# A change to a kernel

A Trainium2 kernel in Tile for eight cores. Each change is traced through the code before it is run; then its result is given, and at the end why.

## The inputs

From the reference program:

~~~python
kernel_name = 'mk_macaron_d1_jaxref_r8_ae27de'
~~~

The reference program's inputs, by name, type and shape, before any split over the cores:

~~~text
L0_attn_hidden_states: bfloat16 [4, 256, 512]
L0_attn_Wqkv: bfloat16 [512, 544]
L0_attn_Wo: bfloat16 [512, 512]
L0_ffn_router_w: bfloat16 [512, 16]
L0_ffn_router_b: bfloat16 [16]
L0_ffn_router_bias: bfloat16 [16]
L0_ffn_ew1: bfloat16 [16, 512, 128]
L0_ffn_eb1: bfloat16 [16, 128]
L0_ffn_ew2: bfloat16 [16, 512, 128]
L0_ffn_eb2: bfloat16 [16, 128]
L0_ffn_ew3: bfloat16 [16, 128, 512]
L0_ffn_eb3: bfloat16 [16, 512]
L0_ffn_sw1: bfloat16 [512, 256]
L0_ffn_sb1: bfloat16 [256]
L0_ffn_sw2: bfloat16 [512, 256]
L0_ffn_sb2: bfloat16 [256]
L0_ffn_sw3: bfloat16 [256, 512]
L0_ffn_sb3: bfloat16 [512]
~~~

## The kernel

This version passes the check below.

~~~python
import numpy as np
import concourse.bass as bass
from concourse import mybir
from concourse.libnrt import PhysicalAddress, logical_to_physical_core_id
from concourse.kernels.custom_comms.operand import get_peer_info
from contextlib import ExitStack
BF = mybir.dt.bfloat16
F32 = mybir.dt.float32
I32 = mybir.dt.int32
ACT = mybir.ActivationFunctionType
ALU = mybir.AluOpType
AX = mybir.AxisListType
ENG = mybir.EngineType
NEG = -1.0e30
QMAX = 3.25
KMAX = 0.5625
OKMIN = 128
NS = 5
WHY = "values are built in 0..31 by the kernel from clamped counts"
def input_shard_spec():
    return {"L0_attn_hidden_states": (("core_a", "core_b"), None, None)}
def _bf(a):
    import ml_dtypes
    return np.asarray(a, dtype=np.float32).astype(ml_dtypes.bfloat16)
def _consts():
    slopes = (2.0 ** -0.25) ** np.arange(1, 33, dtype=np.float64)
    n = np.arange(128)
    qc = np.zeros((2, 8, 128), np.float32)
    kc = np.zeros((2, 2, 128), np.float32)
    for g in range(4):
        b = 32 * g
        for c in range(8):
            s = np.float32(slopes[c * 4 + g])
            hi = np.float32(_bf(s)); mid = np.float32(_bf(s - hi)); lo = np.float32(_bf(s - hi - mid))
            qc[0, c, b + 16], qc[0, c, b + 17], qc[0, c, b + 18] = hi, mid, lo
            qc[1, c, b + 19] = -hi
        for r in range(2):
            kc[r, 0, b + 16:b + 19] = 1.0
            kc[r, 1, b + 16:b + 19] = r
            kc[r, 1, b + 19] = 1.0
    krows = np.stack([2 * n, np.ones(128)]).astype(np.float32)
    small = np.zeros((8, 896), np.float32)
    for c4 in range(4):
        for q in range(2):
            small[2 * c4 + q, 0:128] = qc[q, c4]
            small[2 * c4 + q, 128:256] = qc[q, 4 + c4]
            small[2 * c4 + q, 256 + 128 * c4:384 + 128 * c4] = (np.ones(128), n + np.where(n < 64, 63, 127))[q]
    small[0:2, 768:896] = krows
    ident = np.eye(128, dtype=np.float32)
    clip = np.zeros((2, 128, 2, 64), np.float32)
    add = np.full((2, 128, 4, 64), NEG, np.float32)
    j = np.arange(64)
    for r in range(2):
        own = j[:, None] <= j[None, :]
        oth = (j[:, None] <= j[None, :]) if r == 1 else (j[:, None] < j[None, :])
        clip[r, :, 0] = np.concatenate([own, oth])
        clip[r, :, 1] = np.concatenate([oth, own])
        for col, (first, isown) in enumerate(((0, 1), (0, 0), (64, 0), (64, 1))):
            kp = 2 * (first + j) + (r if isown else 1 - r)
            add[r, :, col, :] = np.where(kp[None, :] <= 2 * n[:, None] + r, 0.0, NEG)
    neg = np.where(clip[:, :, 0] > 0, 0.0, NEG)
    masks = np.concatenate([clip.reshape(2, 128, 128), add.reshape(2, 128, 256), neg], axis=2).reshape(256, 448)
    lim = np.zeros((128, 32), np.float32)
    d = n % 32 < 16
    lim[:, 0] = np.where(d, QMAX, 1000.0)
    lim[:, 1] = lim[:, 0]
    lim[:, 2] = np.where(d, KMAX, 1000.0)
    lim[:, 4] = d
    lim[:, 5] = ~d
    lim[:, 8:24] = np.arange(16)
    lim[:, 24] = n
    low4 = np.concatenate([np.tile(np.arange(16), (128, 1)), np.full((128, 8), 15)], 1).astype(np.int32)
    shared = np.zeros((128, 4), np.float32)
    shared[32:36] = np.eye(4)
    cst = np.concatenate([low4, lim.view(np.int32), _bf(ident).view(np.int32), _bf(shared).view(np.int32)], 1)
    return dict(cst=cst, small=_bf(small), kc=_bf(kc.reshape(4, 128)), masks=_bf(masks))
def _peer(arm, base, r):
    pa = PhysicalAddress.from_phys(logical_to_physical_core_id(base + r, arm.node_id_4), node_id=arm.node_id_4)
    return pa, _route(get_peer_info(arm.pa, pa))
def _route(pi):
    return dict(pid=pi.peer_pid, routing_id=pi.peer_routing_id, dma_engine_mask=pi.peer_dma_mask)
def kernel(tc, ins, outs):
    nc = tc.nc
    i = {k.replace("L0_ffn_", "").replace("L0_attn_", ""): v[:] for k, v in ins.items()}
    out = outs[0][:]
    dram = {n: nc.inline_tensor(a, name=f"c_{n}") for n, a in _consts().items()}
    pin = tc.keep_in_program_order
    with ExitStack() as es:
        P = lambda name, bufs=1, **k: es.enter_context(tc.tile_pool(name=name, bufs=bufs, **k))
        cst = P("cst")
        wk = P("wk", 2)
        ps_a = P("ps_a", 5, space=bass.MemoryType.PSUM)
        ps_w = P("ps_w", 1, space=bass.MemoryType.PSUM)
        ps_y = P("ps_y", 2, space=bass.MemoryType.PSUM)
        bank = lambda shape, name, dt=F32: ps_a.tile(shape, dt, name=name, tag="a")
        wbank = lambda shape, name, dt=F32: ps_w.tile(shape, dt, name=name, tag="w")
        sb = lambda shape, name, dt=BF: cst.tile(shape, dt, name=name)
        mhalf = sb([128, 1], "mhalf", F32)
        nc.vector.memset(mhalf[:], -0.5)
        rb_b = sb([128, 16], "rb_b")
        pin(nc.sync.dma_start(out=rb_b[:], in_=i["router_b"].unsqueeze(0).to_broadcast([128, 16])))
        rb = rb_b[0:1, :]
        rbias_b = sb([128, 16], "rbias_b")
        pin(nc.scalar.dma_start(out=rbias_b[:], in_=i["router_bias"].unsqueeze(0).to_broadcast([128, 16])))
        pid_sp = nc.sync.partition_id()
        par = pid_sp % 2
        x_t = sb([128, 512], "x_t")
        pin(nc.sync.dma_start(out=x_t[:].unsqueeze(1), in_=i["hidden_states"][0].rearrange("(i r) n -> i r n", r=2)[:, bass.ds(par, 1), :]))
        warm = sb([1, 1], "warm", F32)
        pin(nc.scalar.activation(warm[:], mhalf[0:1, :], ACT.Exp))
        cst_t = sb([128, 122], "cst_t", I32)
        pin(nc.scalar.dma_start(out=cst_t[:], in_=dram["cst"][:]))
        low4 = cst_t[:, 0:24]
        lim = cst_t[:, 24:56].bitcast(F32)
        ident = cst_t[:, 56:120].bitcast(BF)
        shsel = cst_t[0:36, 120:122].bitcast(BF)
        sw1 = sb([128, 4, 256], "sw1")
        pin(nc.scalar.dma_start(out=sw1[:], in_=i["sw1"].rearrange("(p c) n -> p c n", c=4)))
        brow = sb([36, 128], "brow")
        b3 = sb([17, 512], "b3")
        pin(nc.gpsimd.dma_start(out=brow[32:34, :], in_=i["sb1"].rearrange("(e n) -> e n", n=128)))
        pin(nc.gpsimd.dma_start(out=brow[34:36, :], in_=i["sb2"].rearrange("(e n) -> e n", n=128)))
        pin(nc.gpsimd.dma_start(out=brow[0:16, :], in_=i["eb1"][:]))
        pin(nc.gpsimd.dma_start(out=brow[16:32, :], in_=i["eb2"][:]))
        pin(nc.gpsimd.dma_start(out=b3[0:16, :], in_=i["eb3"][:]))
        pin(nc.gpsimd.dma_start(out=b3[16:17, :], in_=i["sb3"].unsqueeze(0)))
        rw = sb([128, 4, 16], "rw")
        pin(nc.scalar.dma_start(out=rw[:], in_=i["router_w"].rearrange("(p c) e -> p c e", c=4)))
        sw2 = sb([128, 4, 256], "sw2")
        pin(nc.sync.dma_start(out=sw2[:], in_=i["sw2"].rearrange("(p c) n -> p c n", c=4)))
        sw3 = sb([128, 2, 512], "sw3")
        pin(nc.sync.dma_start(out=sw3[:], in_=i["sw3"].rearrange("(c p) n -> p c n", c=2)))
        small = sb([8, 768 + 128], "small")
        wqkv = sb([128, 4, 544], "wqkv")
        kc = sb([2, 128], "kc")
        masks = sb([128, 448], "masks")
        wo = sb([128, 4, 512], "wo")
        clip = masks[:, 0:128].rearrange("p (c q) -> p c q", c=2)
        addm = masks[:, 128:384]
        negm = masks[:, 384:448].unsqueeze(1).to_broadcast([128, 4, 64])
        def late_loads():
            pin(nc.sync.dma_start(out=wqkv[:], in_=i["Wqkv"].rearrange("(p c) n -> p c n", c=4)))
            pin(nc.sync.dma_start(out=kc[:], in_=dram["kc"][bass.ds(par * 2, 2), :]))
            pin(nc.sync.dma_start(out=small[:], in_=dram["small"][:]))
            pin(nc.sync.dma_start(out=masks[:], in_=dram["masks"][bass.ds(par * 128, 128), :]))
            pin(nc.sync.dma_start(out=wo[:], in_=i["Wo"].rearrange("(c p) n -> p c n", c=4)))
        s1 = [sb([128, 4, 128], f"s1_{s}") for s in range(9)]
        s2 = [sb([128, 4, 128], f"s2_{s}") for s in range(9)]
        s3 = [sb([128, 512], f"s3_{s}") for s in range(9)]
        def load_slots(ss, es):
            for s, e in zip(ss, es):
                d = bass.ds(e, 1)
                pin(nc.sync.dma_start(out=s1[s][:].unsqueeze(1), in_=i["ew1"][d].rearrange("e (p c) n -> p e c n", c=4)))
                pin(nc.sync.dma_start(out=s2[s][:].unsqueeze(1), in_=i["ew2"][d].rearrange("e (p c) n -> p e c n", c=4)))
            for s, e in zip(ss, es):
                pin(nc.sync.dma_start(out=s3[s][:].unsqueeze(1), in_=i["ew3"][bass.ds(e, 1)].rearrange("e p n -> p e n")))
        ones_r = sb([1, 128], "ones_r")
        nc.vector.memset(ones_r[:], 1.0)
        ones = sb([128, 128], "ones")
        pin(nc.vector.memset(ones[:], 1.0))
        zeros = sb([128, 512], "zeros")
        pin(nc.vector.memset(zeros[:], 0.0))
        wqe = sb([128, 4, 8, 4, 32], "wqe")
        wke = sb([128, 4, 4, 32], "wke")
        kxu = sb([128, 288], "kxu")
        nc.gpsimd.memset(kxu[:], 0.0)
        kv_out = sb([128, 160], "kv_out")
        pb = [sb([128, 8, 128], f"pb{n}") for n in range(4)]
        vo = sb([128, 2, 17], "vo")
        nc.gpsimd.memset(vo[:, :, 16:17], 1.0)
        gates = [sb([128, 17], f"gate{n}") for n in range(2)]
        for g in gates:
            nc.gpsimd.memset(g[:, 16:17], 1.0)
        every = [[sb([128, 4, 256], f"every{n}{k}") for k in range(2)] for n in range(2)]
        ident4 = sb([128, 128], "ident4")
        identq = sb([128, 128], "identq")
        one = sb([128, 1], "one", F32)
        nc.gpsimd.memset(one[:], 1.0)
        unc = sb([128, 16], "unc", F32)
        rbias = sb([128, 16], "rbias", F32)
        bT = sb([128, 32], "bT", F32)
        bTh = sb([128, 16], "bTh", F32)
        def setup_rest():
            pin(nc.gpsimd.tensor_scalar(identq[:], ident, 0.25, None, ALU.mult))
            for t in pb:
                pin(nc.gpsimd.memset(t[:, :, 0:64], 0.0))
            pin(nc.gpsimd.memset(wke[:, :, :, 16:32], 0.0))
            for k in range(4):
                pin(nc.gpsimd.memset(wqe[:, k, :, :, 16:32], 0.0))
        wq_in = lambda k: wqkv[:, k, 0:512].rearrange("p (c g d) -> p c g d", g=4, c=8)
        def guess():
            t = lambda name, n=16, dt=F32: sb([128, n], "g_" + name, dt)
            nm, e, m8, a, b, r = t("nm", 1), t("e"), t("m8", 8), t("a"), t("b"), t("r")
            v = lambda f, *z: pin(f(*z))
            v(nc.vector.tensor_reduce, nm[:], rb_b[:], AX.X, ALU.max, True)
            pin(nc.scalar.activation(e[:], rb_b[:], ACT.Exp, bias=nm[:], scale=1.0))
            v(nc.vector.max, m8[:], rbias_b[:])
            v(nc.vector.tensor_scalar, a[:], rbias_b[:], m8[:, 1:2], -1.0, ALU.subtract, ALU.mult)
            v(nc.vector.tensor_scalar, a[:], a[:], 1e-12, 1.0 - 1e-6, ALU.max, ALU.min)
            v(nc.vector.reciprocal, b[:], a[:])
            v(nc.vector.tensor_scalar, e[:], e[:], 1e-25, None, ALU.max)
            v(nc.vector.scalar_tensor_tensor, r[:], b[:], -1.0, e[:], ALU.add, ALU.mult)
            v(nc.vector.scalar_tensor_tensor, rank[:].bitcast(I32), r[:].bitcast(I32), -16, low4[:, 0:16], ALU.bitwise_and, ALU.bitwise_or)
            v(nc.vector.max, r8[:], rank[:])
            v(nc.vector.tensor_tensor, ids[:], r8[:].bitcast(I32), low4[:, 16:24], ALU.bitwise_and)
        rank = sb([128, 16], "rank", F32)
        r8 = sb([128, 8], "r8", F32)
        ids = sb([128, 8], "ids", I32)
        idf = sb([36, 2, 8], "idf", F32)
        sel = sb([36, 2, 8], "sel")
        def after_guess():
            pin(nc.vector.tensor_scalar(unc[:], rank[:], r8[:, NS - 1:NS], 16.0, ALU.is_lt, ALU.mult))
            pin(nc.vector.scalar_tensor_tensor(rbias[:], lim[:, 8:24], -(2.0 ** -21), rbias_b[:], ALU.mult, ALU.add))
            for m in range(2):
                pin(nc.vector.tensor_scalar(idf[:, m, :], ids[0:36, :], 16.0 * m, None, ALU.add))
            pin(nc.vector.tensor_scalar(sel[:].rearrange("p m s -> p (m s)"), idf[:].rearrange("p m s -> p (m s)"), lim[0:36, 24:25], None, ALU.is_equal))
        def bias_columns():
            bp = bank([128, 32], "bp", BF)
            nc.tensor.transpose(bp[:], brow[0:32, :], ident[0:32, 0:32])
            nc.vector.tensor_copy(bT[:], bp[:])
            nc.vector.tensor_scalar(bTh[:], bp[:, 0:16], 0.5, None, ALU.mult)
        def layernorm_T(src, eps, wrap=False, beside=None, beside2=None, beside3=None, copy=None):
            st = wk.tile([128, 6], F32, name="st")
            pin(nc.vector.bn_stats(out=st[:], in_=src))
            if beside:
                beside()
            mv = wk.tile([128, 2], F32, name="mv")
            pin(nc.vector.bn_aggr(out=mv[:], in_=st[:]))
            ve = wk.tile([128, 1], F32, name="ve")
            pin(nc.vector.tensor_scalar(ve[:], mv[:, 1:2], eps, None, ALU.add))
            rstd = wk.tile([128, 1], F32, name="rstd")
            pin(nc.gpsimd.tensor_tensor(rstd[:], ve[:], mhalf[:], ALU.pow))
            if beside2:
                beside2()
            xT = []
            xw = wk.tile([128, 512], BF, name="xw")
            pin(nc.vector.tensor_scalar(xw[:], src if copy is None else copy, mv[:, 0:1], rstd[:], ALU.subtract, ALU.mult))
            if beside3:
                beside3()
            xv = xw[:].rearrange("t (p c) -> t c p", c=4)
            for h in range(2):
                tp = bank([128, 2, 128], "tp", BF)
                for c in range(2):
                    pin(nc.tensor.transpose(tp[:, c, :], xv[:, 2 * h + c, :], ident))
                t = wk.tile([128, 2, 192], BF, name=f"xT{h}")
                pin((nc.scalar.copy if h == 1 else nc.vector.tensor_copy)(t[:, :, 0:128], tp[:]))
                if wrap:
                    pin(nc.gpsimd.tensor_copy(t[:, :, 128:192], t[:, :, 0:64]))
                xT.append(t)
            return lambda c, lo=0, hi=128: xT[c // 2][:, c % 2, lo:hi]
        def warm_pe(dst, n):
            for _ in range(n):
                pin(nc.tensor.matmul(dst, ones[:], zeros[:], start=True, stop=True))
        ALL = [ENG.Activation, ENG.PE, ENG.DVE, ENG.SP, ENG.Pool]
        def load_regs(ap):
            return nc.values_load_multi_w_load_instructions(ap, engines=ALL, min_val=0, max_val=31, skip_runtime_bounds_check_because=WHY)[1]
        def expert_of(v):
            return nc.s_assert_within(v % 16, 0, 15, skip_runtime_bounds_check_because=WHY)
        def mm_hidden(xT, hp, lhs1, lhs2):
            for m, lhs in enumerate((lhs1, lhs2)):
                for c in range(4):
                    nc.tensor.matmul(hp[:, 128 * m:128 * m + 128], lhs(c), xT(c), start=(c == 0), stop=(c == 3))
        def open_group(n, pick):
            hp = bank([128, 512], "hp")
            o = hp[:, 0:256 * n].rearrange("p (m s t) -> p m s t", m=2, s=n)
            for m in range(2):
                pin(nc.tensor.matmul(o[:, m], brow[:], pick(m).unsqueeze(2).to_broadcast([36, n, 128]), start=(m == 0), stop=False))
            return hp
        def open_shared():
            return open_group(2, lambda m: shsel[:, 2 * m:2 * m + 2])
        def open_slots(a, n):
            return open_group(n, lambda m: sel[:, m, a:a + n])
        def mm_group(xT, hp, w1, w2):
            n = len(w1)
            for k in range(n):
                for m, w in enumerate((w1, w2)):
                    o = 128 * (n * m + k)
                    for c in range(4):
                        nc.tensor.matmul(hp[:, o:o + 128], w[k](c), xT(c), start=False, stop=(c == 3 and m == 1 and k == n - 1))
        SW = [[lambda c, w=w, sh=sh: w[:, c, 128 * sh:128 * sh + 128] for sh in range(2)] for w in (sw1, sw2)]
        def hidden_group(hp, n, h, pool=False, late=False, plus=False):
            w = 128 * n
            sg = wk.tile([128, 256], F32, name="sg", bufs=3)
            nc.scalar.activation(sg[:, 0:w], hp[:, 0:w], ACT.Tanh, scale=0.5)
            t1 = wk.tile([128, 256], BF, name="t1g", bufs=3)
            nc.scalar.copy(t1[:, 0:w], hp[:, 0:w])
            u2 = wk.tile([128, 256], BF, name="u2g", bufs=4)
            (pin if late else (lambda z: z))(nc.vector.tensor_tensor(u2[:, 0:w], hp[:, w:2 * w], t1[:, 0:w], ALU.mult))
            def finish():
                if pool:
                    su = wk.tile([128, 256], F32, name="su", bufs=1)
                    nc.gpsimd.tensor_tensor(su[:, 0:w], sg[:, 0:w], u2[:, 0:w], ALU.mult)
                    nc.gpsimd.tensor_tensor(h, su[:, 0:w], u2[:, 0:w], ALU.add)
                elif plus:
                    sp = wk.tile([128, 256], BF, name="sp1", bufs=3)
                    nc.scalar.activation(sp[:, 0:w], sg[:, 0:w], ACT.Identity, bias=one[:], scale=1.0)
                    pin(nc.vector.tensor_tensor(h, sp[:, 0:w], u2[:, 0:w], ALU.mult))
                else:
                    nc.vector.scalar_tensor_tensor(h, sg[:, 0:w], 1.0, u2[:, 0:w], ALU.add, ALU.mult)
            if late:
                return finish
            finish()
        def mm_slot(xT, s, e):
            hp = bank([128, 384], "hp")
            mm_hidden(xT, hp, lambda c: s1[s][:, c, :], lambda c: s2[s][:, c, :])
            d = bass.ds(e, 1)
            return hp, (bT[:, d], bTh[:, d], bT[:, bass.ds(e + 16, 1)])
        def mm_gate(dst, gate, e):
            return nc.tensor.matmul(dst, gate[:, bass.ds(e, 1)].to_broadcast([128, 128]), ident, start=True, stop=True)
        def act_parts(hp, b):
            s = wk.tile([128, 128], F32, name="s", bufs=3)
            nc.scalar.activation(s[:], hp[:, 0:128], ACT.Tanh, bias=b[1], scale=0.5)
            t1 = wk.tile([128, 128], BF, name="t1", bufs=3)
            nc.scalar.activation(t1[:], hp[:, 0:128], ACT.Identity, bias=b[0], scale=1.0)
            return s, t1
        def hidden_gated(hp, b, g, h):
            s, t1 = act_parts(hp, b)
            u = wk.tile([128, 128], F32, name="u", bufs=3)
            nc.vector.scalar_tensor_tensor(u[:], s[:], 1.0, g, ALU.add, ALU.mult)
            u2 = wk.tile([128, 128], BF, name="u2", bufs=3)
            nc.vector.scalar_tensor_tensor(u2[:], hp[:, 128:256], b[2], u[:], ALU.add, ALU.mult)
            nc.vector.tensor_tensor(h, t1[:], u2[:], ALU.mult)
        hall = sb([128, 11, 128], "hall")
        ht = [hall[:, n, :] for n in range(11)]
        def logits(xT):
            lg = bank([128, 16], "lg")
            nc.tensor.matmul(lg[:], ones_r[:], rb, start=True, stop=False)
            for c in range(4):
                nc.tensor.matmul(lg[:], xT(c), rw[:, c, :], start=False, stop=(c == 3))
            return lg
        def router(lg, gate, weight):
            with tc.high_priority():
                nmax = wk.tile([128, 1], F32, name="nmax")
                nc.vector.tensor_reduce(nmax[:], lg[:], AX.X, ALU.max, negate=True)
                ex = wk.tile([128, 16], F32, name="ex")
                sm = wk.tile([128, 1], F32, name="sm")
                nc.scalar.activation(ex[:], lg[:], ACT.Exp, bias=nmax[:], scale=1.0, accum_out=sm[:])
                rs = wk.tile([128, 1], F32, name="rs")
                nc.vector.reciprocal(rs[:], sm[:])
                sc = wk.tile([128, 16], F32, name="sc")
                nc.vector.scalar_tensor_tensor(sc[:], ex[:], rs[:], rbias[:], ALU.mult, ALU.add)
                m8 = wk.tile([128, 8], F32, name="m8")
                nc.vector.max(m8[:], sc[:])
                msk = wk.tile([128, 16], BF, name="msk")
                nc.vector.scalar_tensor_tensor(msk[:], sc[:], m8[:, 1:2], weight, ALU.is_ge, ALU.mult)
                nc.vector.scalar_tensor_tensor(gate[:, 0:16], sc[:], m8[:, 1:2], sc[:], ALU.is_ge, ALU.mult)
            return msk
        def keys(msk, name):
            cnt = wbank([128, 16], "cnt")
            nc.tensor.matmul(cnt[:], ones[:], msk[:], start=True, stop=True)
            key = wk.tile([128, 16], F32, name=name)
            with tc.high_priority():
                nc.vector.scalar_tensor_tensor(key[:], cnt[:], 16.0, lim[:, 8:24], ALU.min, ALU.add)
            return key
        def gate_rows(gate):
            gtp = wbank([17, 128], "gtp", BF)
            nc.tensor.transpose(gtp[:], gate[:], ident)
            gT = wk.tile([17, 128], BF, name="gT")
            with tc.high_priority():
                nc.vector.tensor_scalar(gT[:], gtp[:], 2.0, None, ALU.mult)
            return gT
        def gated_slot(xT, gate, s, e):
            hp, b = mm_slot(xT, s, e)
            mm_gate(hp[:, 256:384], gate, e)
            hidden_gated(hp, b, hp[:, 256:384], ht[s])
        def ffn(xT, y, base, hps, gate):
            w = 512 // len(y)
            lg = logits(xT)
            msk = router(lg, gate, unc[:])
            def out_mm(h, m, start=False, stop=False, ns=range(len(y)), hold=False):
                for n in ns:
                    mm = nc.tensor.matmul(y[n][:], h, m[:, w * n:w * n + w], start=start, stop=stop)
                    if hold:
                        pin(mm)
            W = [[lambda c, w=w[s]: w[:, c, :] for s in range(NS)] for w in (s1, s2)]
            tt = wk.tile([128, NS, 128], BF, name="tt")
            ttf = lambda a, b: tt[:, a:b, :].rearrange("p s t -> p (s t)")
            mm_group(xT, hps[0], *SW)
            hidden_group(hps[0], 2, hall[:, 9:11, :].rearrange("p s t -> p (s t)"), pool=True)
            mm_group(xT, hps[1], W[0][0:2], W[1][0:2])
            f01 = hidden_group(hps[1], 2, ttf(0, 2), late=True, plus=True)
            key = keys(msk, "key")
            gT = gate_rows(gate)
            ki = wk.tile([1, 8], I32, name="ki")
            with tc.high_priority():
                nc.vector.max(ki[:], key[0:1, :])
            mm_group(xT, hps[2], W[0][2:4], W[1][2:4])
            spans = ((0, 2), (2, 4), (4, 5))
            gb = []
            def open_gate(a, b):
                g = bank([128, 128 * (b - a)], "gb")
                for s in range(a, b):
                    pin(mm_gate(g[:, 128 * (s - a):128 * (s - a) + 128], gate, E[s]))
                gb.append(g)
            def apply_gate(n):
                a, b = spans[n]
                pin(nc.vector.tensor_tensor(hall[:, a:b, :].rearrange("p s t -> p (s t)"), ttf(a, b), gb[n][:], ALU.mult))
            f01()
            open_gate(*spans[0])
            open_gate(*spans[1])
            apply_gate(0)
            f23 = hidden_group(hps[2], 2, ttf(2, 4), late=True, plus=True)
            h4 = open_slots(4, 1)
            mm_group(xT, h4, W[0][4:5], W[1][4:5])
            f23()
            apply_gate(1)
            f4 = hidden_group(h4, 1, ttf(4, 5), late=True)
            open_gate(*spans[2])
            f4()
            apply_gate(2)
            (flag,) = load_regs(ki[0:1, 0:1])
            base(out_mm)
            for sh in range(2):
                out_mm(ht[9 + sh], sw3[:, sh, :])
            out_mm(gT[:], b3[:])
            with tc.If(flag >= 16):
                Es = [expert_of(v) for v in load_regs(ids[0:1, 0:8])]
                bias_columns()
                for s in range(NS, 8):
                    gated_slot(xT, gate, s, Es[s])
                    out_mm(ht[s], s3[s][:])
                rest = wk.tile([1, 16], F32, name="rest")
                nc.vector.scalar_tensor_tensor(rest[:], rank[0:1, :], r8[0:1, 7:8], key[0:1, :], ALU.is_lt, ALU.mult)
                kib = wk.tile([1, 8], I32, name="kib")
                nc.vector.max(kib[:], rest[:])
                (v0,) = load_regs(kib[0:1, 0:1])
                with tc.If(v0 >= 16):
                    with tc.For_i(0, 8, 1) as it:
                        (v,) = load_regs(kib[0:1, bass.ds(it, 1)])
                        with tc.If(v >= 16):
                            e = expert_of(v)
                            load_slots([8], [e])
                            gated_slot(xT, gate, 8, e)
                            out_mm(ht[8], s3[8][:])
            for n in range(len(y)):
                for s in range(NS):
                    out_mm(ht[s], s3[s][:], stop=(s == NS - 1), ns=(n,), hold=True)
        groups = [list(range(8))]
        with tc.collective(replica_groups=groups, shared_outs=[t[:] for row in every for t in row] + [kxu[:, 64:208]], sems=5) as cc:
            s_kv, *s_y = cc.sems
            w0 = ps_y.tile([128, 512], F32, name="w0", tag="y")
            warm_pe(w0[:], 17)
            guess()
            pin(nc.vector.tensor_scalar(ident4[:], ident, 4.0, None, ALU.mult))
            y0 = ps_y.tile([128, 512], F32, name="y0", tag="y")
            pin(nc.tensor.matmul(y0[:], ident4[:], x_t[:], start=True, stop=False))
            g_regs = nc.values_load_multi_w_load_instructions(ids[0:1, 0:8], engines=[ENG.SP, ENG.PE], min_val=0, max_val=15, skip_runtime_bounds_check_because=WHY)[1]
            E = list(g_regs)
            load_slots(range(NS), E[0:NS])
            late_loads()
            load_slots(range(NS, 8), E[NS:8])
            xT0 = layernorm_T(x_t[:], 1e-5, beside2=after_guess)
            setup_rest()
            hps0 = [open_shared(), open_slots(0, 2), open_slots(2, 2)]
            ffn(xT0, [y0], lambda out_mm: None, hps0, gates[0])
            x1p = y0[:]
            kp = bank([128, 128], "kp")
            pin(nc.tensor.matmul(kp[:], kc[:], small[0:2, 768:896], start=True, stop=False))
            qps = []
            for hf in range(2):
                qp = (wbank if hf else bank)([128, 4, 128], "qp")
                pin(nc.tensor.matmul(qp[:].rearrange("p c q -> p (c q)"), small[:, 128 * hf:128 * hf + 128], small[:, 256:768], start=True, stop=False))
                qps.append(qp)
            w1 = ps_y.tile([128, 512], F32, name="w1", tag="y")
            warm_pe(w1[:], 6)
            def widen():
                pin(nc.gpsimd.tensor_scalar(wke[:, :, :, 0:16], wqkv[:, :, 512:528].unsqueeze(2).to_broadcast([128, 4, 4, 16]), 0.25, None, ALU.mult))
                for k in range(2):
                    pin(nc.scalar.copy(wqe[:, k, :, :, 0:16], wq_in(k)))
                pin(nc.vector.tensor_copy(wqe[:, 2, :, :, 0:16], wq_in(2)))
                pin(nc.gpsimd.tensor_copy(wqe[:, 3, :, :, 0:16], wq_in(3)))
            x1h = sb([128, 512], "x1h")
            x1l = sb([128, 512], "x1l")
            xT1 = layernorm_T(x1p, 16e-5, True, beside=lambda: pin(nc.scalar.copy(x1h[:], x1p)), copy=x1h[:], beside2=widen)
            for c in range(4):
                pin(nc.tensor.matmul(kp[:], wke[:, c].rearrange("p g d -> p (g d)"), xT1(c), start=False, stop=(c == 3)))
            vp = bank([128, 2, 16], "vp")
            def v_proj(v):
                for c in range(4):
                    pin(nc.tensor.matmul(vp[:, v, :], xT1(c, 64 * v, 64 * v + 128), wqkv[:, c, 528:544], start=(c == 0), stop=(c == 3)))
            v_proj(1)
            pin(nc.vector.tensor_copy(kv_out[:].rearrange("p (b x) -> p b x", x=80)[:, :, 0:64], kp[:].rearrange("p (b x) -> p b x", x=64)))
            pin(nc.scalar.copy(kv_out[:, 64:80], vp[:, 1, :]))
            pin(nc.vector.tensor_tensor(x1l[:], x1p, x1h[:], ALU.subtract))
            for arm in tc.SwitchCoreId([ENG.Pool]):
                me = arm.logical % 8
                base = arm.logical - me
                cc.remote_dma(kxu[:, 64:208], kv_out[:, 0:144], remote_sem=s_kv, **_peer(arm, base, me ^ 1)[1])
            nc.gpsimd.tensor_copy(kxu[:, 0:64], kv_out[:, 0:64])
            nc.gpsimd.tensor_copy(kxu[:, 208:272], kv_out[:, 80:144])
            qx = sb([128, 8, 128], "qx")
            qkm = sb([128, 3], "qkm", F32)
            ka = kxu[:, 0:128]
            kb = kxu[:, 144:272]
            sa = [[], []]
            def score_a(hf, g):
                r = slice(32 * g, 32 * g + 32)
                sp = bank([128, 4, 128], "sp")
                pin(nc.tensor.matmul(sp[:], ka[r], qx[r, 4 * hf:4 * hf + 4, :], start=True, stop=(hf == 0 or g < 2)))
                sa[hf].append(sp)
            def q_proj(hf, c4):
                for c in range(4):
                    pin(nc.tensor.matmul(qps[hf][:, c4, :], wqe[:, c, 4 * hf + c4].rearrange("p g d -> p (g d)"), xT1(c), start=False, stop=(c == 3 and c4 == 3)))
            for c4 in range(4):
                q_proj(0, c4)
            v_proj(0)
            pin(nc.scalar.copy(qx[:, 0:4, :], qps[0][:]))
            pin(nc.scalar.copy(vo[0:64, 0, 0:16], vp[0:64, 0, :]))
            pin(nc.scalar.copy(vo[64:128, 1, 0:16], vp[64:128, 0, :]))
            cc.wait_inc(s_kv, 16, acquire=[kxu[:, 64:208]])
            absmax = lambda n, z: pin(nc.vector.tensor_reduce(qkm[:, n:n + 1], z, AX.XY, ALU.max, apply_absolute_value=True))
            absmax(0, qx[:, 0:4, :])
            absmax(2, kxu[:].rearrange("p (b x) -> p b x", x=144)[:, :, 0:128])
            for c4 in range(3):
                q_proj(1, c4)
            for g in range(4):
                score_a(0, g)
            q_proj(1, 3)
            pin(nc.vector.tensor_copy(qx[:, 4:8, :], qps[1][:]))
            nc.gpsimd.tensor_copy(vo[64:128, 0, 0:16], kxu[64:128, 128:144])
            nc.gpsimd.tensor_copy(vo[0:64, 1, 0:16], kxu[0:64, 128:144])
            wop = wbank([128, 512], "wop")
            av = [ps_y.tile([128, 512], F32, name=f"av{n}", tag="y") for n in range(2)]
            pa_t = [sb([128, 4, 128], f"pa{n}") for n in range(8)]
            rc = sb([128, 2, 16], "rc", F32)
            an = sb([128, 2, 16, 16], "an")
            anf = an[:].rearrange("t b h d -> t (b h d)")
            aT = sb([128, 4, 128], "aT")
            ok = sb([128, 35], "ok")
            def exp_a(hf, g):
                nc.scalar.activation(pa_t[4 * hf + g][:], sa[hf][g][:], ACT.Exp)
            def mask_a(n):
                p = pa_t[n]
                pin(nc.vector.tensor_tensor(p[:, :, 0:64], p[:, :, 0:64], clip[:, 0:1, :].to_broadcast([128, 4, 64]), ALU.mult))
            def open_sums():
                pin(nc.tensor.matmul(wop[:], identq[:], x1h[:], start=True, stop=False))
                pin(nc.tensor.matmul(wop[:], identq[:], x1l[:], start=False, stop=False))
            def scores_b():
                sb_ = []
                for g in range(4):
                    r = slice(32 * g, 32 * g + 32)
                    sp = bank([128, 8, 64], "sb")
                    pin(nc.tensor.matmul(sp[:], kb[r], qx[r, :, 64:128], start=True, stop=True))
                    if g == 1:
                        open_sums()
                    sb_.append(sp)
                for g in range(4):
                    v = pb[g][:, :, 64:128]
                    nc.scalar.activation(v, sb_[g][:], ACT.Exp)
                    nc.vector.tensor_tensor(v, v, clip[:, 1:2, :].to_broadcast([128, 8, 64]), ALU.mult)
            def pv(hf, v, gs, last=False):
                for g in gs:
                    for c4 in range(4):
                        hl = c4 * 4 + g
                        p = pa_t[4 * hf + g][:, c4, :] if v == 0 else pb[g][:, 4 * hf + c4, :]
                        pin(nc.tensor.matmul(av[hf][:, 17 * hl:17 * hl + 17], p, vo[:, v, :], start=False, stop=(last and g == gs[-1] and c4 == 3)))
            def norm(hf):
                vv = av[hf][:, 0:272].rearrange("t (h d) -> t h d", d=17)
                pin(nc.vector.reciprocal(rc[:, hf, :], vv[:, :, 16]))
                pin(nc.vector.tensor_tensor(an[:, hf], vv[:, :, 0:16], rc[:, hf, :].unsqueeze(2).to_broadcast([128, 16, 16]), ALU.mult))
            def flip(hf, atp=None):
                atp = atp or bank([128, 2, 128], "atp", BF)
                for c in range(2):
                    pin(nc.tensor.transpose(atp[:, c, :], anf[:, 128 * (2 * hf + c):128 * (2 * hf + c) + 128], ident))
                return atp
            def out_proj(hf, atp=None, ns=(0, 1)):
                if atp:
                    pin(nc.vector.tensor_copy(aT[:, 2 * hf:2 * hf + 2, :], atp[:]))
                for c in [2 * hf + n for n in ns]:
                    pin(nc.tensor.matmul(wop[:], aT[:, c, :], wo[:, c, :], start=False, stop=(c == 3)))
            for g in range(4):
                exp_a(0, g)
            for g in range(2):
                mask_a(g)
            absmax(1, qx[:, 4:8, :])
            for g in range(2, 4):
                mask_a(g)
            nc.vector.tensor_tensor(ok[:, 32:35], qkm[:], lim[:, 0:3], ALU.is_lt)
            warm_pe(av[0][:], 3)
            scores_b()
            for g in range(2):
                score_a(1, g)
                exp_a(1, g)
            for n in range(2):
                pin(nc.tensor.matmul(av[n][:, 0:272], ident, zeros[:, 0:272], start=True, stop=False))
            pv(0, 0, range(4))
            pv(0, 1, (0, 1))
            for g in (2, 3):
                score_a(1, g)
            for g in (2, 3):
                pin(nc.tensor.matmul(sa[1][g][:, :, 0:64], ident, negm, start=False, stop=True))
                exp_a(1, g)
            pv(0, 1, (2, 3), True)
            for k in range(4):
                pin(nc.tensor.matmul(av[1][:, 0:272], ones[:], zeros[:, 0:272], start=False, stop=False))
            mask_a(4)
            mask_a(5)
            norm(0)
            pv(1, 1, range(4))
            pv(1, 0, (0, 1))
            wz = bank([128, 512], "wz")
            warm_pe(wz[:], 1)
            pv(1, 0, (2,))
            a0 = flip(0)
            pv(1, 0, (3,), True)
            warm_pe(wz[:], 1)
            pin(nc.scalar.copy(aT[:, 0:2, :], a0[:]))
            out_proj(0, ns=(0,))
            norm(1)
            pin(nc.gpsimd.tensor_scalar(ok[:, 0:32], rc[:].rearrange("t b h -> t (b h)"), 1e30, None, ALU.is_le))
            okp = bank([128, 35], "okp")
            pin(nc.tensor.matmul(okp[:], ones[:], ok[:], start=True, stop=True))
            a1 = flip(1)
            out_proj(0, ns=(1,))
            okn = wk.tile([1, 1], I32, name="okn")
            pin(nc.vector.tensor_reduce(okn[:], okp[0:1, :], AX.X, ALU.min))
            pin(nc.vector.tensor_copy(aT[:, 2:4, :], a1[:]))
            out_proj(1)
            _, (okv,) = nc.values_load_multi_w_load_instructions(
                okn[0:1, 0:1], engines=[ENG.PE, ENG.Activation, ENG.DVE, ENG.Pool, ENG.SP], min_val=0, max_val=128,
                skip_runtime_bounds_check_because="a count of 128 rows")
            with tc.If(okv < OKMIN):
                nc.tensor.matmul(wop[:], identq[:], x1h[:], start=True, stop=False)
                nc.tensor.matmul(wop[:], identq[:], x1l[:], start=False, stop=False)
                fb = bank([128, 512], "fb")
                ft = bank([128, 2, 128], "ft", BF)
                with tc.For_i(0, 8, 1) as it:
                    qf = wk.tile([128, 128], BF, name="qf")
                    qt = wk.tile([128, 128], F32, name="qt")
                    fq, fs, fo = fb[:, 0:128], fb[:, 128:384], fb[:, 384:401]
                    wd = [wqe[:, c, bass.ds(it, 1)].squeeze(1).rearrange("p g d -> p (g d)") for c in range(4)]
                    for c in range(4):
                        nc.tensor.matmul(fq, wd[c], xT1(c), start=(c == 0), stop=(c == 3))
                    nc.vector.tensor_scalar(qt[:], qx[:, bass.ds(it, 1), :].squeeze(1), lim[:, 5:6], None, ALU.mult)
                    nc.vector.scalar_tensor_tensor(qf[:], fq, lim[:, 4:5], qt[:], ALU.mult, ALU.add)
                    for g in range(4):
                        r = slice(32 * g, 32 * g + 32)
                        nc.tensor.matmul(fs[:, 0:128], qf[r, :], kxu[r, 0:128], start=True, stop=True)
                        nc.tensor.matmul(fs[:, 128:256], qf[r, :], kxu[r, 144:272], start=True, stop=True)
                        fm = wk.tile([128, 256], F32, name="fm")
                        nc.vector.tensor_tensor(fm[:], fs, addm, ALU.add)
                        mx = wk.tile([128, 1], F32, name="mx")
                        nc.vector.tensor_reduce(mx[:], fm[:], AX.X, ALU.max, negate=True)
                        fp = wk.tile([128, 256], BF, name="fp")
                        nc.scalar.activation(fp[:], fm[:], ACT.Exp, bias=mx[:], scale=1.0)
                        for n in range(2):
                            nc.tensor.transpose(ft[:, n, :], fp[:, 128 * n:128 * n + 128], ident)
                        fpt = wk.tile([128, 2, 128], BF, name="fpt")
                        nc.vector.tensor_copy(fpt[:], ft[:])
                        for n in range(2):
                            nc.tensor.matmul(fo, fpt[:, n, :], vo[:, n, :], start=(n == 0), stop=(n == 1))
                        fr = wk.tile([128, 1], F32, name="fr")
                        nc.vector.reciprocal(fr[:], fo[:, 16:17])
                        nc.vector.tensor_scalar(anf[:, bass.ds(it * 64 + 16 * g, 16)], fo[:, 0:16], fr[:], None, ALU.mult)
                for hf in range(2):
                    out_proj(hf, flip(hf, ft))
            y2 = [ps_y.tile([128, 256], F32, name=f"y2_{n}", tag="y") for n in range(2)]
            w2 = bank([128, 512], "w2")
            warm_pe(w2[:], 2)
            hps = [open_shared(), open_slots(0, 2), open_slots(2, 2)]
            x2h = sb([128, 512], "x2h")
            x2l = sb([128, 512], "x2l")
            def keep_x2():
                pin(nc.scalar.copy(x2h[:], wop[:]))
            def keep_x2l():
                half_x2l(0)
                for n in range(2):
                    pin(nc.tensor.matmul(y2[n][:], ident4[:], x2h[:, 256 * n:256 * n + 256], start=True, stop=False))
                warm_pe(w2[:], 1)
                pin(nc.tensor.matmul(y2[0][:], ident4[:], x2l[:, 0:256], start=False, stop=False))
            def half_x2l(n):
                cs = slice(256 * n, 256 * n + 256)
                pin(nc.vector.tensor_tensor(x2l[:, cs], wop[:, cs], x2h[:, cs], ALU.subtract))
            xT2 = layernorm_T(wop[:], 1e-5, beside=keep_x2, beside2=keep_x2l, beside3=lambda: half_x2l(1), copy=x2h[:])
            ffn(xT2, y2, lambda out_mm: out_mm(ident4[:], x2l[:], ns=(1,)), hps, gates[1])
            yo = [sb([128, 256], f"yo{n}") for n in range(2)]
            nc.scalar.activation(yo[0][:], y2[0][:], ACT.Copy, scale=0.25)
            nc.vector.tensor_scalar(yo[1][:], y2[1][:], 0.25, None, ALU.mult)
            for arm in tc.SwitchCoreId([ENG.Pool]):
                me = arm.logical % 8
                base = arm.logical - me
                for n in range(2):
                    if me != 0:
                        cc.remote_dma(every[n][me % 2][:, me // 2, :], yo[n][:], remote_sem=s_y[2 * n + me % 2], **_peer(arm, base, 0)[1])
                        continue
                    for k in range(2):
                        tot = 0
                        for m in range(2 - k, 8, 2):
                            pm = _peer(arm, base, m)[0]
                            tot += bin(get_peer_info(pm, arm.pa).peer_dma_mask).count("1")
                        cc.wait_inc(s_y[2 * n + k], tot, acquire=[every[n][k][:]])
            of = out.rearrange("b (i r) n -> i b r n", r=2)
            with tc.If(pid_sp == 0):
                for n in range(2):
                    cs = slice(256 * n, 256 * n + 256)
                    nc.sync.dma_start(out=of[:, 0, 0, cs], in_=yo[n][:])
                for n in range(2):
                    cs = slice(256 * n, 256 * n + 256)
                    nc.sync.dma_start(out=of[:, 1:4, 0, cs], in_=every[n][0][:, 1:4, :])
                    nc.sync.dma_start(out=of[:, :, 1, cs], in_=every[n][1][:])
~~~

## The check

Each version is built for the chip and then run in the instruction-level simulator with its race detector on. The run must end, and the outputs must be finite and agree with the reference within bounds. A version can fail by a data race, a semaphore race, a deadlock, NaN or inf, wrong values, a read of memory that it has not written, or a refusal by the build. The simulator fills memory that was never written with NaN and refuses most reads of bytes that still belong to an earlier tile. Tile gives a tile its slot at its first write; tiles of one tag take their slots in the order in which the code first writes them, while other ready work may be reordered; a deadlock over slots is found when the kernel is built. The race detector takes semaphore waits and drains, with what follows from them, as order. Queue order serves between TensorE's matmuls and transposes, except in the row-tile case below; on another engine it does not order a compute instruction's write after an earlier compute instruction's read, whatever the distance. It also counts as data races, when nothing orders them, two engines on one PSUM bank and 32-partition quadrant, reads included; two matmuls from different row tiles of one tiling mode into one bank and quadrant; and two Pool instructions in which different Q7 cores both read or both write the same 16 partitions, the cores being counted from each operand's start partition. A wait on an engine's compute instruction covers its earlier compute instructions. Most reads of SBUF or PSUM bytes last written under another tensor's name are refused, padding included.

## Change 1, to the kernel above

~~~diff
--- before.py
+++ after.py
@@ -69,6 +69,8 @@
     lim[:, 5] = ~d
     lim[:, 8:24] = np.arange(16)
     lim[:, 24] = n
+    lim[:, 25] = -lim[:, 0]
+    lim[:, 26] = -lim[:, 2]
     low4 = np.concatenate([np.tile(np.arange(16), (128, 1)), np.full((128, 8), 15)], 1).astype(np.int32)
     shared = np.zeros((128, 4), np.float32)
     shared[32:36] = np.eye(4)
@@ -165,6 +167,7 @@
         kxu = sb([128, 288], "kxu")
         nc.gpsimd.memset(kxu[:], 0.0)
         kv_out = sb([128, 160], "kv_out")
+        kraw = sb([128, 2, 128], "kraw")
         pb = [sb([128, 8, 128], f"pb{n}") for n in range(4)]
         vo = sb([128, 2, 17], "vo")
         nc.gpsimd.memset(vo[:, :, 16:17], 1.0)
@@ -436,7 +439,7 @@
                 for s in range(NS):
                     out_mm(ht[s], s3[s][:], stop=(s == NS - 1), ns=(n,), hold=True)
         groups = [list(range(8))]
-        with tc.collective(replica_groups=groups, shared_outs=[t[:] for row in every for t in row] + [kxu[:, 64:208]], sems=5) as cc:
+        with tc.collective(replica_groups=groups, shared_outs=[t[:] for row in every for t in row] + [kxu[:, 64:208], kraw[:, 1, :]], sems=5) as cc:
             s_kv, *s_y = cc.sems
             w0 = ps_y.tile([128, 512], F32, name="w0", tag="y")
             warm_pe(w0[:], 17)
@@ -454,14 +457,12 @@
             hps0 = [open_shared(), open_slots(0, 2), open_slots(2, 2)]
             ffn(xT0, [y0], lambda out_mm: None, hps0, gates[0])
             x1p = y0[:]
+            w1 = bank([128, 512], "w1")
             kp = bank([128, 128], "kp")
             pin(nc.tensor.matmul(kp[:], kc[:], small[0:2, 768:896], start=True, stop=False))
-            qps = []
-            for hf in range(2):
-                qp = (wbank if hf else bank)([128, 4, 128], "qp")
-                pin(nc.tensor.matmul(qp[:].rearrange("p c q -> p (c q)"), small[:, 128 * hf:128 * hf + 128], small[:, 256:768], start=True, stop=False))
-                qps.append(qp)
-            w1 = ps_y.tile([128, 512], F32, name="w1", tag="y")
+            qps = [bank([128, 2, 128], "qa"), ps_y.tile([128, 2, 128], F32, name="qb", tag="y"), wbank([128, 4, 128], "qc")]
+            for qp, a, o, n in zip(qps, (0, 0, 128), (0, 256, 0), (256, 256, 512)):
+                pin(nc.tensor.matmul(qp[:].rearrange("p c q -> p (c q)"), small[:, a:a + 128], small[:, 256 + o:256 + o + n], start=True, stop=False))
             warm_pe(w1[:], 6)
             def widen():
                 pin(nc.gpsimd.tensor_scalar(wke[:, :, :, 0:16], wqkv[:, :, 512:528].unsqueeze(2).to_broadcast([128, 4, 4, 16]), 0.25, None, ALU.mult))
@@ -479,13 +480,16 @@
                 for c in range(4):
                     pin(nc.tensor.matmul(vp[:, v, :], xT1(c, 64 * v, 64 * v + 128), wqkv[:, c, 528:544], start=(c == 0), stop=(c == 3)))
             v_proj(1)
-            pin(nc.vector.tensor_copy(kv_out[:].rearrange("p (b x) -> p b x", x=80)[:, :, 0:64], kp[:].rearrange("p (b x) -> p b x", x=64)))
+            clamp = lambda o, z, hi, lo: pin(nc.vector.tensor_scalar(o, z, lim[:, hi:hi + 1], lim[:, lo:lo + 1], ALU.min, ALU.max))
+            clamp(kv_out[:].rearrange("p (b x) -> p b x", x=80)[:, :, 0:64], kp[:].rearrange("p (b x) -> p b x", x=64), 2, 26)
+            pin(nc.vector.tensor_copy(kraw[:, 0, :], kp[:]))
             pin(nc.scalar.copy(kv_out[:, 64:80], vp[:, 1, :]))
             pin(nc.vector.tensor_tensor(x1l[:], x1p, x1h[:], ALU.subtract))
             for arm in tc.SwitchCoreId([ENG.Pool]):
                 me = arm.logical % 8
                 base = arm.logical - me
                 cc.remote_dma(kxu[:, 64:208], kv_out[:, 0:144], remote_sem=s_kv, **_peer(arm, base, me ^ 1)[1])
+                cc.remote_dma(kraw[:, 1, :], kraw[:, 0, :], remote_sem=s_kv, **_peer(arm, base, me ^ 1)[1])
             nc.gpsimd.tensor_copy(kxu[:, 0:64], kv_out[:, 0:64])
             nc.gpsimd.tensor_copy(kxu[:, 208:272], kv_out[:, 80:144])
             qx = sb([128, 8, 128], "qx")
@@ -500,14 +504,16 @@
                 sa[hf].append(sp)
             def q_proj(hf, c4):
                 for c in range(4):
-                    pin(nc.tensor.matmul(qps[hf][:, c4, :], wqe[:, c, 4 * hf + c4].rearrange("p g d -> p (g d)"), xT1(c), start=False, stop=(c == 3 and c4 == 3)))
+                    o = qps[2][:, c4, :] if hf else qps[c4 // 2][:, c4 % 2, :]
+                    pin(nc.tensor.matmul(o, wqe[:, c, 4 * hf + c4].rearrange("p g d -> p (g d)"), xT1(c), start=False, stop=(c == 3 and (c4 == 3 or c4 == 1 and hf == 0))))
             for c4 in range(4):
                 q_proj(0, c4)
             v_proj(0)
-            pin(nc.scalar.copy(qx[:, 0:4, :], qps[0][:]))
+            for n in range(2):
+                clamp(qx[:, 2 * n:2 * n + 2, :], qps[n][:], 0, 25)
             pin(nc.scalar.copy(vo[0:64, 0, 0:16], vp[0:64, 0, :]))
             pin(nc.scalar.copy(vo[64:128, 1, 0:16], vp[64:128, 0, :]))
-            cc.wait_inc(s_kv, 16, acquire=[kxu[:, 64:208]])
+            cc.wait_inc(s_kv, 32, acquire=[kxu[:, 64:208], kraw[:, 1, :]])
             absmax = lambda n, z: pin(nc.vector.tensor_reduce(qkm[:, n:n + 1], z, AX.XY, ALU.max, apply_absolute_value=True))
             absmax(0, qx[:, 0:4, :])
             absmax(2, kxu[:].rearrange("p (b x) -> p b x", x=144)[:, :, 0:128])
@@ -516,7 +522,7 @@
             for g in range(4):
                 score_a(0, g)
             q_proj(1, 3)
-            pin(nc.vector.tensor_copy(qx[:, 4:8, :], qps[1][:]))
+            clamp(qx[:, 4:8, :], qps[2][:], 0, 25)
             nc.gpsimd.tensor_copy(vo[64:128, 0, 0:16], kxu[64:128, 128:144])
             nc.gpsimd.tensor_copy(vo[0:64, 1, 0:16], kxu[0:64, 128:144])
             wop = wbank([128, 512], "wop")
@@ -635,8 +641,8 @@
                     nc.vector.scalar_tensor_tensor(qf[:], fq, lim[:, 4:5], qt[:], ALU.mult, ALU.add)
                     for g in range(4):
                         r = slice(32 * g, 32 * g + 32)
-                        nc.tensor.matmul(fs[:, 0:128], qf[r, :], kxu[r, 0:128], start=True, stop=True)
-                        nc.tensor.matmul(fs[:, 128:256], qf[r, :], kxu[r, 144:272], start=True, stop=True)
+                        for n, (k, h) in enumerate(((0, 0), (1, 0), (1, 1), (0, 1))):
+                            nc.tensor.matmul(fs[:, 64 * n:64 * n + 64], qf[r, :], kraw[r, k, 64 * h:64 * h + 64], start=True, stop=True)
                         fm = wk.tile([128, 256], F32, name="fm")
                         nc.vector.tensor_tensor(fm[:], fs, addm, ALU.add)
                         mx = wk.tile([128, 1], F32, name="mx")
~~~

### Trace

1. Hunks in order.
 - `lim` columns 25 and 26 get the negated limits; `cst` stays 122 words wide.
 - New SBUF tile `kraw` [128,2,128] bf16, 512 B per partition; `kraw[:, 1, :]` joins `shared_outs`.
 - `w1` moves from tag "y" to tag "a". The first query accumulator splits into `qa` (tag "a") and `qb` (tag "y"); `qc` stays in tag "w".
 - The key copy becomes a `clamp` into `kv_out`, and a raw copy goes to `kraw[:, 0, :]`.
 - A second `remote_dma` increments `s_kv`, and the wait goes from 16 to 32.
 - `q_proj` picks its accumulator and stop flags anew; the `qx` copies become DVE clamps.
 - The fallback's two 128-column score matmuls become four of 64 columns that read `kraw`.

2. Constants. Is a column of `lim` overwritten? Columns used are 0 to 5, 8 to 23 and 24; 25 and 26 were zero and unused. `lim[:, 25] = -lim[:, 0]` stands after columns 0 and 2 are set. Data rows (n % 32 < 16) get -3.25 and -0.5625, the others -1000. Position rows hold at most 255 for keys. For queries the largest is about 0.84 × 254 = 214. Neither reaches 1000.

3. Is the clamp legal? `tensor_scalar(o, z, lim[:, hi:hi + 1], lim[:, lo:lo + 1], ALU.min, ALU.max)` has one PSUM tensor and two fp32 SBUF pointer scalars. The Trainium skill's VectorE page requires two [P,1] scalars to share a dtype, and these do. The PSUM page allows at most one PSUM tensor input and does not count pointer scalars. The output is bf16 in SBUF. Key shapes are [128,2,64] on both sides, with steps 80 and 64.

4. Does clamping hide a violation from the test? `ok[:, 32:35]` is `qkm < lim`. A clamped value is exactly 3.25 or 0.5625, both exact in bf16, and neither is strictly below its limit, so `ok` becomes 0 and the fallback runs. In-range values pass through unchanged.

5. Tag "y", two slots, in first-write order: `w0`, `y0`, `qb`, `av0`, `av1`. `qb` takes the place in this order that `w1` had. `w0` has only warm matmuls, so its slot is free for `qb`. `y0` is last read by the `x1l` subtraction, `qb` by the second clamp. `av0` is first written by `warm_pe(av[0][:], 3)`, after both in program order. Neither last read depends on `av0` or `av1`, so there is no cycle.

6. Tag "a", five slots: `kp`, `qa`, `w1`, `tp`, `tp`, `vp`, then four `sp`. `w1 = bank(...)` is called before `kp` but first written by `warm_pe(w1[:], 6)` after the query openings; the slot comes with that write. At most `kp`, `qa`, `w1`, two `tp` fill five. `vp` needs a sixth tile, and `w1` has ended after its six matmuls. At the first `score_a`, must `kp`, `qa` and `vp` be free to give four slots? `kp` ends at the `kraw` copy, `qa` at its clamp, and `vp` at the two `vo` scalar copies. All three precede the scores, and none waits on a score.

7. Query accumulation. The zip gives (a,o,n) = (0,0,256), (0,256,256), (128,0,512). So `qa` reads `small[:, 256:512]`, `qb` reads `small[:, 512:768]`, and `qc` all 512 columns with the second weight half. These match the block at 256 + 128*c4. `q_proj(0,0)` and `(0,1)` go to `qa` planes 0 and 1; `(0,2)` and `(0,3)` to `qb` planes 0 and 1. Stop is set at c=3 for c4=1 and c4=3 when hf=0, and only c4=3 when hf=1. The Trainium skill's PSUM page says `first_mm` clears one whole bank. Each accumulator owns its bank and opens once, so no partial sum is lost.

8. `qx` writes: n=0 covers planes 0:2 and n=1 planes 2:4, each [128,2,128], then 4:8 from `qc`. `absmax` and `score_a` follow as dependants. The copy moved from ScalarE to DVE; Tile orders these accesses from the tile history.

9. Semaphore. Can 32 be met early? The earlier single transfer was waited for at 16 and the new one uses the same peer route, so the total is 32. Both increments come from the one partner `me ^ 1`. The DMA page warns that two DMAs sharing a semaphore may fill an intermediate count; here the sole wait is for the sum, so both have landed. Both sends precede `wait_inc`, so partners do not block each other.

10. `kraw` bytes. Half 0 is written by `tensor_copy(kraw[:, 0, :], kp[:])` before its send. Half 1 is written only by the peer; it has no local memset, but `every` also has none, and both are declared in `shared_outs`. How `tc.collective` reserves them is not printed. The halves are disjoint 256 B ranges. `acquire=[kxu[:, 64:208], kraw[:, 1, :]]` puts the fallback's reads behind the wait. Nothing rewrites half 0 after the send.

11. Fallback order. The old slices gave own first half, peer first, peer second, own second, because `kxu[:, 64:208]` received `kv_out[:, 0:144]` and own halves sat at 0:64 and 208:272. The pairs `((0, 0), (1, 0), (1, 1), (0, 1))` give the same order, which matches `addm`. Queries are recomputed raw through `fq`; only position rows come from `qx`.

12. Fallback bank rules. Four matmuls of one g share one row tile and write columns 0, 64, 128 and 192 of `fs`. Could g and g+1 meet as different row tiles in that bank? The next g overwrites bytes that `fm` reads, so it waits for that DVE read, which waited for the earlier matmuls. Clearing bits matters little: each score block is complete after one matmul. The `fo` pair lies in the same bank, but its two matmuls become ready together after `fpt` and stand adjacent in the code.

13. Names. The new loop variables `a`, `o`, `n`, `k`, `h` shadow nothing that a later closure reads, since each helper binds its own. The 512 B growth is small.

14. No fault was found. The riskiest new access is the PE read of `kraw[r, 1, ...]` after a remote write; `cc.wait_inc(s_kv, 32, acquire=[..., kraw[:, 1, :]])` closes it. The remaining doubt is the slot schedule for tags "a" and "y", which traced without a cycle. The forecast is a pass.

Verdict before the run: it passes the check (chance of passing: 85 in 100).

### Result

The version passed the check.

## Why change 1 passed

A near version produced NaN or inf:

~~~text
concourse.bass_interp.WorkerFailure: Worker process crashed during simulation: 3 (exit code 1), 4 (exit code 1)
Worker 3 raised bass_rust.NonfiniteError: dt.float32@sp_1243_set:[[512, 128], [1, 512]]_acted has 27055 nonfinite elements, 41.28265380859375%
(The other workers' errors are in this exception's `raised`, and on stderr.)
~~~

From that version to this one (the hunks that bear on the fault; 5 others are left out):

~~~diff
--- before.py
+++ after.py
@@ -70,5 +70,6 @@
     lim[:, 8:24] = np.arange(16)
     lim[:, 24] = n
-    lim[:, 25] = np.where(d, 3000.0, 1.0)
+    lim[:, 25] = -lim[:, 0]
+    lim[:, 26] = -lim[:, 2]
     low4 = np.concatenate([np.tile(np.arange(16), (128, 1)), np.full((128, 8), 15)], 1).astype(np.int32)
     shared = np.zeros((128, 4), np.float32)
@@ -481,5 +481,7 @@
                     pin(nc.tensor.matmul(vp[:, v, :], xT1(c, 64 * v, 64 * v + 128), wqkv[:, c, 528:544], start=(c == 0), stop=(c == 3)))
             v_proj(1)
-            pin(nc.vector.tensor_copy(kv_out[:].rearrange("p (b x) -> p b x", x=80)[:, :, 0:64], kp[:].rearrange("p (b x) -> p b x", x=64)))
+            clamp = lambda o, z, hi, lo: pin(nc.vector.tensor_scalar(o, z, lim[:, hi:hi + 1], lim[:, lo:lo + 1], ALU.min, ALU.max))
+            clamp(kv_out[:].rearrange("p (b x) -> p b x", x=80)[:, :, 0:64], kp[:].rearrange("p (b x) -> p b x", x=64), 2, 26)
+            pin(nc.vector.tensor_copy(kraw[:, 0, :], kp[:]))
             pin(nc.scalar.copy(kv_out[:, 64:80], vp[:, 1, :]))
             pin(nc.vector.tensor_tensor(x1l[:], x1p, x1h[:], ALU.subtract))
@@ -502,12 +505,14 @@
             def q_proj(hf, c4):
                 for c in range(4):
-                    pin(nc.tensor.matmul(qps[hf][:, c4, :], wqe[:, c, 4 * hf + c4].rearrange("p g d -> p (g d)"), xT1(c), start=False, stop=(c == 3 and c4 == 3)))
+                    o = qps[2][:, c4, :] if hf else qps[c4 // 2][:, c4 % 2, :]
+                    pin(nc.tensor.matmul(o, wqe[:, c, 4 * hf + c4].rearrange("p g d -> p (g d)"), xT1(c), start=False, stop=(c == 3 and (c4 == 3 or c4 == 1 and hf == 0))))
             for c4 in range(4):
                 q_proj(0, c4)
             v_proj(0)
-            pin(nc.scalar.activation(qx[:, 0:4, :], qps[0][:], ACT.Copy, scale=lim[:, 25:26]))
+            for n in range(2):
+                clamp(qx[:, 2 * n:2 * n + 2, :], qps[n][:], 0, 25)
             pin(nc.scalar.copy(vo[0:64, 0, 0:16], vp[0:64, 0, :]))
             pin(nc.scalar.copy(vo[64:128, 1, 0:16], vp[64:128, 0, :]))
-            cc.wait_inc(s_kv, 16, acquire=[kxu[:, 64:208]])
+            cc.wait_inc(s_kv, 32, acquire=[kxu[:, 64:208], kraw[:, 1, :]])
             absmax = lambda n, z: pin(nc.vector.tensor_reduce(qkm[:, n:n + 1], z, AX.XY, ALU.max, apply_absolute_value=True))
             absmax(0, qx[:, 0:4, :])
@@ -518,5 +523,5 @@
                 score_a(0, g)
             q_proj(1, 3)
-            pin(nc.vector.tensor_scalar(qx[:, 4:8, :], qps[1][:], lim[:, 25:26], None, ALU.mult))
+            clamp(qx[:, 4:8, :], qps[2][:], 0, 25)
             nc.gpsimd.tensor_copy(vo[64:128, 0, 0:16], kxu[64:128, 128:144])
             nc.gpsimd.tensor_copy(vo[0:64, 1, 0:16], kxu[0:64, 128:144])
~~~

The place most easily broken is the fast path's unshifted `nc.scalar.activation(pa_t[4 * hf + g][:], sa[hf][g][:], ACT.Exp)`. It always runs, and only afterwards does `okv < OKMIN` choose the fallback, so the test cannot keep an overflow out of the exponential.

The code's bound is the rule. Sixteen data rows give at most 16 × 3.25 × 0.5625 = 29.25. The position rows give at most a distance of 64 times the largest slope 0.841, about 53.8. The sum, about 83, lies below fp32's exponential limit of about 88.7. Here `clamp(qx[:, 2 * n:2 * n + 2, :], qps[n][:], 0, 25)`, its twin for `qx[:, 4:8, :]` and the key clamp into `kv_out` enforce that bound for any input. `kraw` and `fq` keep unclamped values for the fallback.

The near version put `np.where(d, 3000.0, 1.0)` in column 25, multiplied the queries by it and clamped nothing. Its message names a float32 `_acted` set of 128 × 512 with 27055 nonfinite elements, which is 41.28 % of 65536. The set's name begins with `sp`, the name that `score_a` gives its tile in `sp = bank([128, 4, 128], "sp")`, which is 512 float32 columns wide: it is the exponential of a score tile. In the kernel before the change, the check's inputs must have kept the scores finite.

On a chip. No chip run of this version is shown, and a pass in the simulator leaves that open.

The trace in hindsight. The forecast was right. Step 2's "Columns used are 0 to 5" wrongly counts column 3 of `lim`, which is never set or read; nothing rests on it.

Steps 3, 4 and 11 came nearest: legal clamps, their limits caught by the strict `is_lt`, and raw values kept for the fallback. None asked whether `ACT.Exp` stays finite before the fallback is chosen, the risk the near version shows.

Step 9's "Both sends precede `wait_inc`, so partners do not block each other" gives a false reason: by default `wait_inc` executes nothing and holds no engine; later uses of the acquired buffers wait.

Step 10 left `tc.collective`'s reservation unseen, and step 12 guessed that the `fo` pair stays adjacent. The pass settles the slot doubts for tags "a" and "y" and the count of 32; whether the fallback ran is not shown.

To carry over. When a fast path takes an exponential without a maximum shift and tests its range only afterwards, bound the exponent's argument from its operands, since the simulator's check stops the run at the inf, before the fallback can replace the result. Check too that the fallback still reads unclamped values.
